# A change to a kernel

A Trainium2 kernel in raw Bass. Each change is traced through the code before it is run; then its result is given, and at the end why.

## The inputs

From the reference program:

~~~python
kernel_name = 'mk_flamingo_gated_d2_seqx_r8_37bc33'
~~~

The reference program's inputs, by name, type and shape:

~~~text
x: float32 [2, 512, 128]
ctx_768: float32 [2, 154, 96]
g_xattn: float32 [2]
g_ffn: float32 [2]
L0_xattn_Wq: float32 [128, 128]
L0_xattn_bq: float32 [128]
L0_xattn_Wk: float32 [96, 128]
L0_xattn_bk: float32 [128]
L0_xattn_Wv: float32 [96, 128]
L0_xattn_bv: float32 [128]
L0_xattn_W1: float32 [128, 256]
L0_xattn_b1: float32 [256]
L0_xattn_W2: float32 [256, 128]
L0_xattn_b2: float32 [128]
L0_ffn_w_gate: int32 [384, 128]
L0_ffn_w_up: int32 [384, 128]
L0_ffn_w_down: int32 [128, 384]
L1_xattn_Wq: float32 [128, 128]
L1_xattn_bq: float32 [128]
L1_xattn_Wk: float32 [96, 128]
L1_xattn_bk: float32 [128]
L1_xattn_Wv: float32 [96, 128]
L1_xattn_bv: float32 [128]
L1_xattn_Wo: float32 [128, 128]
L1_xattn_bo: float32 [128]
L1_ffn_Ws: float32 [128, 8]
L1_ffn_bs: float32 [8]
L1_ffn_Wg: float32 [8, 128, 344]
L1_ffn_Wu: float32 [8, 128, 344]
L1_ffn_Wd: float32 [8, 344, 128]
~~~

## The kernel

This version passes the check below. Parts that the changes do not touch are left out, as marked.

~~~python
import concourse.bass as bass
from concourse import mybir
from contextlib import ExitStack
import numpy as np
F32 = mybir.dt.float32
F32R = mybir.dt.float32r
I32 = mybir.dt.int32
U32 = mybir.dt.uint32
ALU = mybir.AluOpType
ACT = mybir.ActivationFunctionType
AX = mybir.AxisListType
B, T, D = 2, 512, 128
QT = T // 128
S, C = 154, 96
H, DH = 16, 8
G, J = 4, 4
SM = 128
SR = S - SM
KB = 160
HID = 2 * D
FH = 384
E, EF = 8, 344
FT = 3
EW = E * EF
PAD = FT * 128 - EF
SCALE = DH ** -0.5
CLAMP = 10000.0
FLOOR = 80.0
DEQ = 1.0 / 127.0
EPS = 1e-5
A_BANK, E_BANK, PV_BANK, TR_BANK, G_BANK = (0, 1), (2, 3), 4, 5, (6, 7)
def units():
    return [(l, b, j) for l in range(2) for b in range(B) for j in range(J)]
SKEW = {
    "tensor": {},
    "vector": {"shift": -1.6, "share": 1.0, "values": -3.0, "up": 0.5, "down": 1.5},
    "scalar": {"shift": 0.5, "values": 1.2},
    "gpsimd": {},
}
EXPERTS = 21.8
CHAIN = 2.2
def schedule():
    first = {(0, 0): 0, (0, 1): 4, (1, 0): 12, (1, 1): 16}
    out = []
    def put(at, *steps, every=CHAIN):
        for n, step in enumerate(steps):
            out.append((at + n * every, step))
    put(-30, ("norm", 0, 0), ("normed", 0, 0), ("turn", 0, 0), ("query", 0, 0))
    put(2.5, ("norm", 0, 1), ("normed", 0, 1), ("turn", 0, 1), ("query", 0, 1))
    for u, (l, b, j) in enumerate(units()):
        slot = 8 * (first[l, b] + j)
        put(slot, *[("scan", u, k) for k in range(2 * QT)], every=1)
        put(slot + 8 + 1.5, ("shift", u))
        put(slot + 16 + 0.1, *[("exps", u, t) for t in range(5)], every=1)
        put(slot + 24 + 2.1, ("values", u))
        put(slot + 32 + 5.1, ("share", u))
    for b in range(B):
        put(8 * (first[0, b] + 8) - 1.7, ("join", 0, b), ("mlp_up", b, 0), ("mlp_up", b, 1), ("mlp_down", b),
            ("norm", 1, b), ("normed", 1, b), ("turn", 1, b), ("ffn_up", b, 0), ("ffn_up", b, 1),
            ("ffn_up", b, 2), ("ffn_down", b), ("norm", 2, b), ("normed", 2, b), ("turn", 2, b), ("query", 1, b))
        put(8 * (first[1, b] + 8) - 1.7, ("join", 1, b), ("out_proj", b), ("norm", 3, b), ("normed", 3, b),
            ("turn", 3, b), ("route", b))
    put(8 * 9.8, *[("split", n) for n in range(2 * E)], every=3.5)
    for b in range(B):
        for e in range(E):
            at = 8 * EXPERTS + 8 * (b * E + e)
            for f in range(FT):
                put(at + 8 * f / 3, ("up", e, b, f))
            put(at + 9, ("down", e, b))
    return out
def ordered(timed, engine):
    skew = SKEW[engine]
    return [step for _, step in sorted(timed, key=lambda x: x[0] + skew.get(x[1][0], 0))]
def turns(steps, users):
    out, n = {}, 0
    for step in steps:
        if step[0] in users:
            out[step] = n
            n += users[step[0]]
    return out
def flamingo(nc, a, out):
    TIMED = schedule()
    STEPS = ordered(TIMED, "tensor")
    UNITS = units()
    SETUP = [("keys", 0), ("values_in", 0), ("values_in", 1), ("keys", 1)]
    g_turn = turns(SETUP + STEPS, {"keys": 1, "values_in": 1, "query": 1, "mlp_up": 1, "mlp_down": 1,
                                   "ffn_up": 2, "ffn_down": 1, "out_proj": 1, "route": 1, "down": 1})
    tr_turn = turns(STEPS, {"shift": 1, "share": 1, "join": 1, "turn": 1})
    norm_no = turns(STEPS, {"norm": 1})
    join_no = turns(STEPS, {"join": 1})
    ctx = ExitStack()
    with ctx:
        def sb(name, shape, dt=F32):
            return ctx.enter_context(nc.sbuf_tensor(name, shape, dt))
        def sem(name):
            return ctx.enter_context(nc.semaphore(name))
        x = sb("x", [128, B * QT, D])
        xn = sb("xn", [128, B, QT, D])
        xt = sb("xt", [128, B, T])
        x_hi = sb("x_hi", [128, B, T], F32R)
        x_lo = sb("x_lo", [128, B, T], F32R)
        qk_hi = sb("qk_hi", [128, B, T])
        qk_lo = sb("qk_lo", [128, B, T])
        q_st = [sb("q_st0", [128, B, J, T], F32R), sb("q_st1", [128, B, J, T], F32R)]
# ... lines 105 to 109 left out
        pv = sb("pv", [128, 2, T])
        o_tok = sb("o_tok", [128, B, QT, D])
        o_t = sb("o_t", [128, T])
        hid = sb("hid", [128, 3, T])
        sg = sb("sg", [128, T])
# ... lines 115 to 127 left out
        ident = sb("ident", [128, 128])
        iota = sb("iota", [128, E])
        bs = sb("bs", [128, E])
        ws = sb("ws", [128, E])
        raw = sb("raw", [128, 4, EF])
        f_int = raw[:].rearrange("p n f -> p (n f)")[:, 0:3 * FH].bitcast(I32).rearrange("p (n f) -> p n f", n=3)
        eg_hi = sb("eg_hi", [128, EW + PAD], F32R)
        eu_hi = sb("eu_hi", [128, EW + PAD], F32R)
        ed = sb("ed", [128, E, FT, D])
        room = [st[:].rearrange("p a b c -> p (a b c)") for st in (k_st[0], q_st[0])]
        eg_lo, eu_lo = room[0][:, 0:EW + PAD], room[1][:, 0:EW + PAD]
        hidden = [[hid[:, f, :] for f in range(FT)], [qk_lo[:, 0, :], qk_lo[:, 1, :], sg[:]]]
        gate_in = sb("gate_in", [128, 4])
        gate = sb("gate", [128, 4])
        stats = sb("stats", [128, B, QT, 6])
# ... lines 143 to 155 left out
        comb = sb("comb", [128, B, QT, E])
        ps = ctx.enter_context(nc.psum_tensor("ps", [128, 8, 512], F32))
        KW = B * KB
# ... lines 159 to 162 left out
        ld_ctx, ld_q, ld_const = (sem(n) for n in ("ld_ctx", "ld_q", "ld_const"))
        ld_x = [sem(f"ld_x{b}") for b in range(B)]
        ld_mlp, ld_ffn, ld_moe, ld_gate = (sem(n) for n in ("ld_mlp", "ld_ffn", "ld_moe", "ld_gate"))
        ld_ed = sem("ld_ed")
        ld_raw = [sem(f"ld_raw{n}") for n in range(4)]
        zeroed = sem("zeroed")
        zeroed_rest = sem("zeroed_rest")
# ... lines 170 to 176 left out
        a_full, a_read = sem("a_full"), sem("a_read")
        e_full, e_read = sem("e_full"), sem("e_read")
        pv_full, pv_read = sem("pv_full"), sem("pv_read")
        tr_full, tr_read = sem("tr_full"), sem("tr_read")
        g_full = [sem("g_full0"), sem("g_full1")]
        g_read = [sem("g_read0"), sem("g_read1")]
        q_hi_done = sem("q_hi_done")
        q_in = [sem(f"q_in{n}") for n in range(2 * B)]
# ... lines 185 to 192 left out
        routed = sem("routed")
        chain = sem("chain")
        pool_chain = sem("pool_chain")
        split_hi, split_lo = sem("split_hi"), sem("split_lo")
        eg_full, eu_full = sem("eg_full"), sem("eu_full")
        e_silu, e_hid = sem("e_silu"), sem("e_hid")
        stored = sem("stored")
        def g_bank(turn):
            return ps[:, G_BANK[turn % 2], :]
        def wait_g_free(eng, turn):
            if turn >= 2:
                eng.wait_ge(g_read[turn % 2], turn // 2)
        def wait_g_full(eng, turn):
            eng.wait_ge(g_full[turn % 2], turn // 2 + 1)
        def wait_g_read(eng, turn):
            eng.wait_ge(g_read[turn % 2], turn // 2 + 1)
        tr = ps[:, TR_BANK, :]
        def expert_halves(n):
            w, e = n // E, n % E
            hi, lo = (eg_hi[:], eg_lo) if w == 0 else (eu_hi[:], eu_lo)
            return hi[:, e * EF:(e + 1) * EF], lo[:, e * EF:(e + 1) * EF]
        def stack_keys(engine, l, j):
            for first, to, width in ((0, 0, SM), (SM, G * SM, 32)):
                keys = k_rows[l][:, j, :].rearrange("p (b c) -> p b c", b=B)[:, :, first:first + width]
                last = engine.tensor_tensor(
                    k_st[l][:, j, :, to:to + G * width].rearrange("p b (g c) -> p b g c", g=G),
                    keys.unsqueeze(2).broadcast_to([128, B, G, width]),
                    head_mask[:].unsqueeze(1).unsqueeze(3).broadcast_to([128, B, G, width]), ALU.mult)
            return last
        LAST = len(UNITS)
        block = ctx.enter_context(nc.Block())
        @block.sync
        def _(sp):
            sp.dma_start(x[:, 0:QT, :], a["x"][0]).then_inc(ld_x[0], 16)
            sp.dma_start(ctx_t[0:C, :, 0:S], a["ctx_t"]).then_inc(ld_ctx, 16)
            sp.dma_start(wk[:, :, :], a["wk"]).then_inc(ld_ctx, 16)
            sp.dma_start(wv[:, :, :], a["wv"]).then_inc(ld_ctx, 16)
            sp.dma_start(x[:, QT:2 * QT, :], a["x"][1]).then_inc(ld_x[1], 16)
            def load_keys(l):
                wait_g_read(sp, g_turn[("keys", l)])
                for r, src in enumerate((k_hi[l], k_hi[l], k_lo[l])):
                    sp.dma_start(k_rows[l][32 * r:32 * r + 32, :, :], src).then_inc(k_in[l], 16)
            load_keys(0)
            weights = [(w, e) for w in range(2) for e in range(E)]
            def load_raw(n):
                w, e = weights[n]
                sp.dma_start(raw[:, n % 4, :], a[("eg", "eu")[w]][e]).then_inc(ld_raw[n % 4], 16)
            for step in STEPS:
                if step[0] == "split":
                    n = step[1]
                    if n == 0:
                        sp.wait_ge(w_ready, 2)
                        for m in range(3):
                            load_raw(m)
                        sp.dma_start(ed[:], a["ed"]).then_inc(ld_ed, 16)
                    if n + 3 < len(weights):
                        if n >= 1:
                            sp.wait_ge(split_lo, n)
                        load_raw(n + 3)
                if step[0] == "query":
                    _, l, b = step
                    wait_g_read(sp, g_turn[step])
                    for r, src in enumerate((qk_hi, qk_lo, qk_hi)):
                        sp.dma_start(q_st[l][32 * r:32 * r + 32, b, :, :].bitcast(F32), src[:, b, :])\
                            .then_inc(q_in[l * B + b], 16)
                    if (l, b) == (0, 0):
                        load_keys(1)
            for b in range(B):
                wait_g_read(sp, g_turn[("down", E - 1, b)])
                sp.dma_start(out[b], x[:, b * QT:(b + 1) * QT, :]).then_inc(stored, 16)
            sp.wait_ge(stored, 16 * B)
        @block.gpsimd
        def _(pool):
            nc.gpsimd.memset(v_rest[:].bitcast(U32), 0).then_inc(zeroed_rest, 1)
            pool.wait_ge(zeroed_rest, 1)
            nc.gpsimd.memset(q_st[0][96:128, 1, :, :].bitcast(U32), 0).then_inc(zeroed_rest, 1)
            pool.wait_ge(zeroed_rest, 2)
            nc.gpsimd.memset(q_st[1][96:128, :, :, :].bitcast(U32), 0).then_inc(zeroed_rest, 1)
            links = [0]
            def link(ins):
                links[0] += 1
                ins.then_inc(pool_chain, 1)
                pool.wait_ge(pool_chain, links[0])
            pool.wait_ge(ld_const, 48)
            pool.wait_ge(rows_one, 1)
            pool.wait_ge(zeroed_rest, 3)
            for step in ordered(TIMED, "gpsimd"):
                if step[0] == "norm":
                    _, i, b = step
                    pool.wait_ge(var_done, norm_no[step] + 1)
                    link(nc.gpsimd.tensor_scalar(rstd[:, b, :], mv[:, b, :, 1], EPS, None, ALU.add))
                    nc.gpsimd.tensor_tensor(rstd[:, b, :], rstd[:, b, :], mhalf[:], ALU.pow).then_inc(rstd_done, 1)
                if step[0] == "normed":
                    _, i, b = step
                    if i in (0, 2):
                        pool.wait_ge(xn_done, norm_no[("norm", i, b)] + 1)
                        pool.wait_ge(w_ready, 1)
                        xb = x[:, b * QT:(b + 1) * QT, :]
                        nc.gpsimd.tensor_tensor(xb, xb, bias_out[:, i // 2:i // 2 + 1, :].broadcast_to([128, QT, D]),
                                                ALU.add).then_inc(biased, 1)
                    if (i, b) == (0, 1):
                        pool.wait_ge(k_in[1], 16 * 3)
                        pool.wait_ge(rows_one, 1)
                        for j in range(J):
                            stack_keys(nc.gpsimd, 1, j).then_inc(k_ready[1], 1)
                if step[0] == "split":
                    n = step[1]
                    pool.wait_ge(split_hi, n + 1)
                    if n == 0:
                        pool.wait_ge(e_full, 5 * B * J)
                        nc.gpsimd.memset(eg_lo[:, EW:].bitcast(U32), 0)
                        link(nc.gpsimd.memset(eu_lo[:, EW:].bitcast(U32), 0))
                    hi, lo = expert_halves(n)
                    nc.gpsimd.tensor_tensor(lo, raw[:, n % 4, 0:lo.shape[1]], hi.bitcast(F32), ALU.subtract)\
                        .then_inc(split_lo, 1)
        @block.scalar
        def _(act):
            act.dma_start(ident[:], a["ident"]).then_inc(ld_const, 16)
            act.dma_start(head_mask[:], a["head_mask"]).then_inc(ld_const, 16)
            act.dma_start(is_rest[:], a["is_rest"]).then_inc(ld_const, 16)
# ... lines 313 to 334 left out
            for step in ordered(TIMED, "scalar"):
# ... lines 336 to 365 left out
                elif kind == "join":
                    n = join_no[step]
                    act.wait_ge(tr_full, tr_turn[step] + 1)
                    if n >= 1:
# ... lines 370 to 372 left out
                        else:
                            wait_g_full(act, g_turn[("out_proj", before[2])])
                    nc.scalar.copy(o_t[:], tr).then_inc(tr_read, 1)
                elif kind == "turn":
                    _, i, b = step
                    act.wait_ge(tr_full, tr_turn[step] + 1)
                    nc.scalar.copy(xt[:, b, :], tr).then_inc(tr_read, 1)
                    if i == 3:
                        act.wait_ge(tr_read, tr_turn[step] + 1)
                        nc.scalar.copy(x_hi[:, b, :], xt[:, b, :]).then_inc(halves_hi, 1)
                elif kind == "mlp_up":
                    _, b, f = step
                    turn = g_turn[step]
                    wait_g_full(act, turn)
                    if b:
                        wait_g_full(act, g_turn[("ffn_down", b - 1)])
                    nc.scalar.activation(hid[:, f, :], g_bank(turn), ACT.Relu, bias=b1[:, f:f + 1])\
                        .then_inc(g_read[turn % 2], 1)
                elif kind == "ffn_up":
                    _, b, f = step
                    turn = g_turn[step]
                    wait_g_full(act, turn)
                    if ups:
                        wait_g_read(act, last_up + 1)
                    nc.scalar.activation(sg[:], g_bank(turn), ACT.Silu).then_inc(g_read[turn % 2], 1)
                    last_up = turn
                    ups += 1
# ... lines 400 to 403 left out
                elif kind == "split":
                    n = step[1]
                    act.wait_ge(ld_raw[n % 4], 16 * (n // 4 + 1))
                    hi, _ = expert_halves(n)
                    nc.scalar.copy(hi, raw[:, n % 4, 0:hi.shape[1]]).then_inc(split_hi, 1)
                elif kind == "up":
                    _, e, b, f = step
                    n = (b * E + e) * FT + f
                    act.wait_ge(eg_full, n + 1)
                    if n >= 2:
                        act.wait_ge(e_hid, n - 1)
                    else:
                        act.wait_ge(q_in[2 * B - 1], 16 * 3)
                    nc.scalar.activation(qk_hi[:, n % 2, :], ps[:, A_BANK[n % 2], :], ACT.Silu).then_inc(e_silu, 1)
        @block.vector
        def _(dve):
            links = [0]
            def link(ins):
                links[0] += 1
                ins.then_inc(chain, 1)
                dve.wait_ge(chain, links[0])
            nc.vector.memset(mhalf[:], -0.5)
# ... lines 426 to 434 left out
            last.then_inc(rows_one, 1)
            nc.vector.memset(q_st[0][96:128, 0, :, :].bitcast(U32), 0)
            nc.vector.memset(v_main[:], 1.0).then_inc(zeroed, 1)
            nc.vector.memset(eg_hi[:, EW:].bitcast(U32), 0)
            nc.vector.memset(eu_hi[:, EW:].bitcast(U32), 0).then_inc(zeroed, 1)
            dve.wait_ge(ld_q, 32)
            nc.vector.tensor_scalar(wq[:], wq[:], SCALE, None, ALU.mult)
            nc.vector.tensor_scalar(bq[:], bq[:], SCALE, None, ALU.mult)
# ... lines 443 to 446 left out
            for step in SETUP:
                turn = g_turn[step]
                wait_g_full(dve, turn)
                if step[0] == "keys":
                    l = step[1]
                    dve.wait_ge(k_hi_done, l + 1)
                    nc.vector.tensor_tensor(k_lo[l].bitcast(F32R), g_bank(turn)[:, 0:KW], k_hi[l],
                                            ALU.subtract).then_inc(g_read[turn % 2], 1)
                else:
                    b = step[1]
                    if b == 0:
                        dve.wait_ge(zeroed, 1)
                        dve.wait_ge(zeroed_rest, 3)
                        dve.wait_ge(ld_const, 48)
# ... lines 461 to 476 left out
            def stack_layer_0():
                dve.wait_ge(ld_const, 48)
                dve.wait_ge(k_in[0], 16 * 3)
                dve.wait_ge(rows_one, 1)
                for j in range(J):
                    stack_keys(nc.vector, 0, j).then_inc(k_ready[0], 1)
                dve.wait_ge(ld_ffn, 16)
                nc.vector.tensor_scalar(f_w[:], f_int, DEQ, None, ALU.mult).then_inc(w_ready, 1)
            for step in ordered(TIMED, "vector"):
# ... lines 486 to 573 left out
                elif kind == "ffn_up":
# ... lines 575 to 578 left out
                    nc.vector.tensor_tensor(hid[:, f, :], sg[:], g_bank(turn + 1), ALU.mult)\
                        .then_inc(g_read[(turn + 1) % 2], 1)
                elif kind == "route":
                    b = step[1]
# ... lines 583 to 587 left out
                    nc.vector.tensor_tensor(logit[:], bank, bs[:].unsqueeze(1).broadcast_to([128, QT, E]),
                                            ALU.add).then_inc(g_read[turn % 2], 1)
                    wait_g_read(dve, turn)
                    for q in range(QT):
# ... lines 592 to 609 left out
                    nc.vector.tensor_tensor(comb[:, b, :, :], pick[:, 0, :, :], pick[:, 1, :, :], ALU.add)\
                        .then_inc(routed, 1)
                elif kind == "up":
                    _, e, b, f = step
                    n = (b * E + e) * FT + f
                    dve.wait_ge(e_silu, n + 1)
                    dve.wait_ge(eu_full, n + 1)
                    i = b * E + e
                    if i >= 2 and f == 0:
                        wait_g_full(dve, g_turn[("down", (i - 2) % E, (i - 2) // E)])
                    if i == 0:
                        wait_g_full(dve, g_turn[("ffn_down", B - 1)])
                    if i == 1:
                        dve.wait_ge(q_in[2 * B - 1], 16 * 3)
                    nc.vector.tensor_tensor(hidden[i % 2][f], qk_hi[:, n % 2, :], ps[:, E_BANK[n % 2], :], ALU.mult)\
                        .then_inc(e_hid, 1)
                elif kind == "down":
                    _, e, b = step
                    turn = g_turn[step]
                    wait_g_full(dve, turn)
                    if e:
                        wait_g_read(dve, g_turn[("down", e - 1, b)])
                    else:
                        dve.wait_ge(routed, b + 1)
                    for q in range(QT):
                        xb = x[:, b * QT + q, :]
                        last = nc.vector.scalar_tensor_tensor(xb, g_bank(turn)[:, q * D:(q + 1) * D],
                                                              comb[:, b, q, e:e + 1], xb, ALU.mult, ALU.add)
                    last.then_inc(g_read[turn % 2], 1)
        @block.tensor
        def _(pe):
            def mm(o, lhsT, rhs, start=True, stop=True):
                return nc.tensor.matmul(o, lhsT, rhs, start=start, stop=stop, skip_group_check=True)
            pe.wait_ge(ctx_ready, 1)
            for step in SETUP:
# ... lines 645 to 649 left out
                else:
                    b = step[1]
                    mm(bank[:, 0:2 * D], ctx_t[:, b, 0:SM], wv[:].rearrange("c l d -> c (l d)"))
                    last = mm(bank[:, 2 * D:4 * D], ctx_r[:, b, :, :].rearrange("c g k -> c (g k)"),
                              wv[:].rearrange("c l d -> c (l d)"))
                last.then_inc(g_full[turn % 2], 1)
            pe.wait_ge(ld_const, 48)
            for step in ordered(TIMED, "tensor"):
                kind = step[0]
                if kind == "turn":
# ... lines 660 to 662 left out
                    if turn:
                        pe.wait_ge(tr_read, turn)
                    for q in range(QT):
                        last = nc.tensor.transpose(tr[:, q * 128:(q + 1) * 128], xn[:, b, q, :], ident[:])
                    last.then_inc(tr_full, 1)
                elif kind == "query":
                    _, l, b = step
# ... lines 670 to 765 left out
                elif kind == "out_proj":
# ... lines 767 to 771 left out
                    for q in range(QT):
                        last = mm(g_bank(turn)[:, q * D:(q + 1) * D], o_t[:, q * 128:(q + 1) * 128], wo[:])
                    last.then_inc(g_full[turn % 2], 1)
                elif kind == "ffn_up":
                    _, b, f = step
                    turn = g_turn[step]
                    if f == 0:
                        pe.wait_ge(w_ready, 2)
                        pe.wait_ge(tr_read, tr_turn[("turn", 1, b)] + 1)
                    for n in range(2):
                        wait_g_free(pe, turn + n)
                        mm(g_bank(turn + n), f_w[:, n, f * 128:(f + 1) * 128], xt[:, b, :])\
                            .then_inc(g_full[(turn + n) % 2], 1)
                elif kind == "ffn_down":
                    b = step[1]
                    turn = g_turn[step]
                    for f in range(3):
                        wait_g_read(pe, g_turn[("ffn_up", b, f)] + 1)
                    wait_g_free(pe, turn)
                    for q in range(QT):
                        for f in range(3):
                            last = mm(g_bank(turn)[:, q * D:(q + 1) * D], hid[:, f, q * 128:(q + 1) * 128],
                                      f_w[:, 2, f * 128:(f + 1) * 128], start=(f == 0), stop=(f == 2))
                    last.then_inc(g_full[turn % 2], 1)
                elif kind == "route":
                    b = step[1]
                    turn = g_turn[step]
                    pe.wait_ge(tr_read, tr_turn[("turn", 3, b)] + 1)
                    wait_g_free(pe, turn)
                    for q in range(QT):
                        last = mm(g_bank(turn)[:, q * E:(q + 1) * E], xt[:, b, q * 128:(q + 1) * 128], ws[:])
                    last.then_inc(g_full[turn % 2], 1)
                elif kind == "up":
                    _, e, b, f = step
                    n = (b * E + e) * FT + f
                    if e == 0 and f == 0:
                        pe.wait_ge(halves_done, b + 1)
                        pe.wait_ge(split_lo, 2 * E)
                        pe.wait_ge(zeroed, 2)
                        if b == 0:
                            pe.wait_ge(a_read, 2 * QT * LAST)
                            pe.wait_ge(e_read, 5 * LAST)
                    first = e * EF + f * 128
                    for hi, lo, bank, full, used in ((eg_hi[:], eg_lo, A_BANK, eg_full, e_silu),
                                                     (eu_hi[:], eu_lo, E_BANK, eu_full, e_hid)):
                        if n >= 2:
                            pe.wait_ge(used, n - 1)
                        o = ps[:, bank[n % 2], :]
                        mm(o, hi[:, first:first + 128], x_hi[:, b, :], stop=False)
                        mm(o, hi[:, first:first + 128], x_lo[:, b, :], start=False, stop=False)
                        mm(o, lo[:, first:first + 128], x_hi[:, b, :], start=False).then_inc(full, 1)
                elif kind == "down":
                    _, e, b = step
                    i = b * E + e
                    turn = g_turn[step]
                    if i == 0:
                        pe.wait_ge(ld_ed, 16)
                    pe.wait_ge(e_hid, FT * (i + 1))
                    wait_g_free(pe, turn)
                    for q in range(QT):
                        o = g_bank(turn)[:, q * D:(q + 1) * D]
                        for f in range(FT):
                            last = mm(o, hidden[i % 2][f][:, q * 128:(q + 1) * 128], ed[:, e, f, :],
                                      start=(f == 0), stop=(f == FT - 1))
                    last.then_inc(g_full[turn % 2], 1)
def kernel(**inputs):
    import numpy as _np
    import concourse.bacc as _bacc
    from concourse import mybir as _mybir
    from concourse.bass_utils import run_bass_kernel_spmd as _run
    i = {k: _np.asarray(v) for k, v in inputs.items()}
    tok = lambda v: v.reshape(B, QT, 128, D).transpose(0, 2, 1, 3)
    heads = lambda v: v.reshape(-1, G, J, DH).transpose(0, 1, 3, 2).reshape(-1, D)
    row = lambda v, n=128: _np.broadcast_to(v.reshape(1, -1), (n, v.size))
    ctx_rows = lambda w, b: _np.concatenate([w, b.reshape(1, -1)], 0)
    head_mask = _np.zeros((128, G), _np.float32)
    for g in range(G):
        for r in range(3):
            head_mask[32 * r + DH * g:32 * r + DH * (g + 1), g] = 1.0
        head_mask[[96 + g, 96 + G + g], g] = -1.0
    is_rest = (_np.arange(128) % 32 < SR).astype(_np.float32).reshape(128, 1)
    down = i["L1_ffn_Wd"]
    arrays = {
        "x": tok(i["x"]),
        "ctx_t": i["ctx_768"].transpose(2, 0, 1),
        "wk": _np.stack([ctx_rows(heads(i[f"L{l}_xattn_Wk"]), heads(i[f"L{l}_xattn_bk"])) for l in range(2)], 1),
        "wv": _np.stack([ctx_rows(i[f"L{l}_xattn_Wv"], i[f"L{l}_xattn_bv"]) for l in range(2)], 1),
        "wq": _np.stack([heads(i[f"L{l}_xattn_Wq"]) for l in range(2)], 1),
        "bq": _np.stack([heads(i[f"L{l}_xattn_bq"])[0] for l in range(2)], 1),
        "is_rest": is_rest,
        "head_mask": head_mask,
        "ident": _np.eye(128, dtype=_np.float32),
        "iota": row(_np.arange(E, dtype=_np.float32)),
        "gates": row(_np.concatenate([i["g_xattn"], i["g_ffn"]])),
        "bias_out": _np.broadcast_to(_np.stack([i["L0_xattn_b2"], i["L1_xattn_bo"]])[None], (128, 2, D)),
        "w1": i["L0_xattn_W1"], "b1": i["L0_xattn_b1"].reshape(2, 128).T,
        "w2": i["L0_xattn_W2"].reshape(2, 128, D).transpose(1, 0, 2),
        "wo": i["L1_xattn_Wo"],
        "f_int": _np.stack([i["L0_ffn_w_gate"].T, i["L0_ffn_w_up"].T,
                            i["L0_ffn_w_down"].T.reshape(3, 128, D).transpose(1, 0, 2).reshape(128, FH)], 1),
        "ws": i["L1_ffn_Ws"], "bs": row(i["L1_ffn_bs"]),
        "eg": i["L1_ffn_Wg"], "eu": i["L1_ffn_Wu"],
        "ed": _np.pad(down, ((0, 0), (0, PAD), (0, 0))).reshape(E, FT, 128, D).transpose(2, 0, 1, 3),
    }
    arrays = {k: _np.ascontiguousarray(v) for k, v in arrays.items()}
    nc = _bacc.Bacc("TRN2", target_bir_lowering=False, num_devices=1)
    aps = {k: nc.dram_tensor(f"in_{k}", v.shape, _mybir.dt.from_np(v.dtype), kind="ExternalInput").ap()
           for k, v in arrays.items()}
    out = nc.dram_tensor("out", (B, 128, QT, D), _mybir.dt.float32, kind="ExternalOutput").ap()
    flamingo(nc, aps, out)
    got = _run(nc, [{f"in_{k}": v for k, v in arrays.items()}], core_ids=[0]).results[0]["out"]
    return _np.asarray(got).reshape(B, 128, QT, D).transpose(0, 2, 1, 3).reshape(B, T, D)
~~~

## The check

Each version is built for the chip and then run in the instruction-level simulator with its race detector on. The run must end, and the outputs must be finite and agree with the reference within bounds. A version can fail by a data race, a semaphore race, a deadlock, NaN or inf, wrong values, a read of memory that it has not written, or a refusal by the build. The simulator fills memory that was never written with NaN and refuses most reads of bytes that still belong to an earlier tile. The race detector takes semaphore waits and drains, with what follows from them, as order. Queue order serves between TensorE's matmuls and transposes, except in the row-tile case below; on another engine it does not order a compute instruction's write after an earlier compute instruction's read, whatever the distance. It also counts as data races, when nothing orders them, two engines on one PSUM bank and 32-partition quadrant, reads included; two matmuls from different row tiles of one tiling mode into one bank and quadrant; and two Pool instructions in which different Q7 cores both read or both write the same 16 partitions, the cores being counted from each operand's start partition. A wait on an engine's compute instruction covers its earlier compute instructions. Most reads of SBUF or PSUM bytes last written under another tensor's name are refused, padding included.

## Change 1, to the kernel above

~~~diff
--- before.py
+++ after.py
@@ -20,9 +20,11 @@
 HID = 2 * D
 FH = 384
 E, EF = 8, 344
-FT = 3
-EW = E * EF
-PAD = FT * 128 - EF
+FP = 352
+ET = E * FP // 128
+CHUNK = 384
+CHUNKS = -(-ET * 128 // CHUNK)
+RING = 4
 SCALE = DH ** -0.5
 CLAMP = 10000.0
 FLOOR = 80.0
@@ -33,11 +35,13 @@
     return [(l, b, j) for l in range(2) for b in range(B) for j in range(J)]
 SKEW = {
     "tensor": {},
-    "vector": {"shift": -1.6, "share": 1.0, "values": -3.0, "up": 0.5, "down": 1.5},
+    "vector": {"shift": -1.6, "share": 1.0, "values": -3.0, "up": 0.5},
     "scalar": {"shift": 0.5, "values": 1.2},
     "gpsimd": {},
 }
 EXPERTS = 21.8
+SPLITS = 3.0
+TILE = 3.0
 CHAIN = 2.2
 def schedule():
     first = {(0, 0): 0, (0, 1): 4, (1, 0): 12, (1, 1): 16}
@@ -60,14 +64,29 @@
             ("ffn_up", b, 2), ("ffn_down", b), ("norm", 2, b), ("normed", 2, b), ("turn", 2, b), ("query", 1, b))
         put(8 * (first[1, b] + 8) - 1.7, ("join", 1, b), ("out_proj", b), ("norm", 3, b), ("normed", 3, b),
             ("turn", 3, b), ("route", b))
-    put(8 * 9.8, *[("split", n) for n in range(2 * E)], every=3.5)
+    put(8 * 9.8, *[("split", n) for n in range(3 * CHUNKS)], every=SPLITS)
     for b in range(B):
-        for e in range(E):
-            at = 8 * EXPERTS + 8 * (b * E + e)
-            for f in range(FT):
-                put(at + 8 * f / 3, ("up", e, b, f))
-            put(at + 9, ("down", e, b))
+        put(8 * (first[1, b] + 8) - 1.7 + 6.5 * CHAIN, ("comb", b))
+    for n in range(B * ET):
+        at = 8 * EXPERTS + n * TILE
+        put(at, ("up", n))
+        put(at + TILE * 1.5, ("weigh", n))
+        put(at + TILE * 2.1, ("down", n))
+    for b in range(B):
+        put(8 * EXPERTS + ((b + 1) * ET + 3.2) * TILE, ("finish", b))
     return out
+def experts_of(t):
+    parts = []
+    for row in range(4):
+        e = hidden_block(t, row)[0]
+        if parts and parts[-1][0] == e:
+            parts[-1] = (e, parts[-1][1], 32 * row + 32)
+        else:
+            parts.append((e, 32 * row, 32 * row + 32))
+    return parts
+def hidden_block(t, row):
+    turned = (row + 1) % 4 if t % 11 == 8 else row
+    return divmod(4 * t + turned, FP // 32)
 def ordered(timed, engine):
     skew = SKEW[engine]
     return [step for _, step in sorted(timed, key=lambda x: x[0] + skew.get(x[1][0], 0))]
@@ -78,14 +97,14 @@
             out[step] = n
             n += users[step[0]]
     return out
-def flamingo(nc, a, out):
+def flamingo(nc, a, comb_rows, out):
     TIMED = schedule()
     STEPS = ordered(TIMED, "tensor")
     UNITS = units()
     SETUP = [("keys", 0), ("values_in", 0), ("values_in", 1), ("keys", 1)]
     g_turn = turns(SETUP + STEPS, {"keys": 1, "values_in": 1, "query": 1, "mlp_up": 1, "mlp_down": 1,
-                                   "ffn_up": 2, "ffn_down": 1, "out_proj": 1, "route": 1, "down": 1})
-    tr_turn = turns(STEPS, {"shift": 1, "share": 1, "join": 1, "turn": 1})
+                                   "ffn_up": 2, "ffn_down": 1, "out_proj": 1, "route": 1})
+    tr_turn = turns(STEPS, {"shift": 1, "share": 1, "join": 1, "turn": 1, "comb": 1, "finish": 1})
     norm_no = turns(STEPS, {"norm": 1})
     join_no = turns(STEPS, {"join": 1})
     ctx = ExitStack()
@@ -129,14 +148,16 @@
         iota = sb("iota", [128, E])
         bs = sb("bs", [128, E])
         ws = sb("ws", [128, E])
-        raw = sb("raw", [128, 4, EF])
+        raw = sb("raw", [128, 4, CHUNK])
         f_int = raw[:].rearrange("p n f -> p (n f)")[:, 0:3 * FH].bitcast(I32).rearrange("p (n f) -> p n f", n=3)
-        eg_hi = sb("eg_hi", [128, EW + PAD], F32R)
-        eu_hi = sb("eu_hi", [128, EW + PAD], F32R)
-        ed = sb("ed", [128, E, FT, D])
+        w_hi = [sb(name, [128, ET * 128], F32R) for name in ("eg_hi", "eu_hi", "ed_hi")]
         room = [st[:].rearrange("p a b c -> p (a b c)") for st in (k_st[0], q_st[0])]
-        eg_lo, eu_lo = room[0][:, 0:EW + PAD], room[1][:, 0:EW + PAD]
-        hidden = [[hid[:, f, :] for f in range(FT)], [qk_lo[:, 0, :], qk_lo[:, 1, :], sg[:]]]
+        comb_t = sb("comb_t", [E, B, T])
+        comb_row = q_st[1][:, 0, :, :].bitcast(F32)
+        h_silu = [t[:, 0, :, :].rearrange("p q d -> p (q d)") for t in (xn, o_tok)]
+        h_all = [hid[:, n, :] for n in range(3)] + [sg[:]]
+        h_hi = [half[:, n, :].bitcast(F32R) for half in (qk_lo, qk_hi) for n in range(2)]
+        h_lo = [q_st[1][:, 1, n, :] for n in range(RING)]
         gate_in = sb("gate_in", [128, 4])
         gate = sb("gate", [128, 4])
         stats = sb("stats", [128, B, QT, 6])
@@ -163,7 +184,6 @@
         ld_ctx, ld_q, ld_const = (sem(n) for n in ("ld_ctx", "ld_q", "ld_const"))
         ld_x = [sem(f"ld_x{b}") for b in range(B)]
         ld_mlp, ld_ffn, ld_moe, ld_gate = (sem(n) for n in ("ld_mlp", "ld_ffn", "ld_moe", "ld_gate"))
-        ld_ed = sem("ld_ed")
         ld_raw = [sem(f"ld_raw{n}") for n in range(4)]
         zeroed = sem("zeroed")
         zeroed_rest = sem("zeroed_rest")
@@ -196,6 +216,11 @@
         split_hi, split_lo = sem("split_hi"), sem("split_lo")
         eg_full, eu_full = sem("eg_full"), sem("eu_full")
         e_silu, e_hid = sem("e_silu"), sem("e_hid")
+        weighed, h_hi_done, h_lo_done = sem("weighed"), sem("h_hi_done"), sem("h_lo_done")
+        y_added = sem("y_added")
+        y_read, finished = sem("y_read"), sem("finished")
+        comb_out = sem("comb_out")
+        comb_in = [sem(f"comb_in{n}") for n in range(RING)]
         stored = sem("stored")
         def g_bank(turn):
             return ps[:, G_BANK[turn % 2], :]
@@ -207,10 +232,19 @@
         def wait_g_read(eng, turn):
             eng.wait_ge(g_read[turn % 2], turn // 2 + 1)
         tr = ps[:, TR_BANK, :]
-        def expert_halves(n):
-            w, e = n // E, n % E
-            hi, lo = (eg_hi[:], eg_lo) if w == 0 else (eu_hi[:], eu_lo)
-            return hi[:, e * EF:(e + 1) * EF], lo[:, e * EF:(e + 1) * EF]
+        def w_lo(w, first, last):
+            base = (0, 0, ET * 128)[w]
+            if w == 1 or w == 2 and first >= 6 * CHUNK:
+                return room[1][:, base - 6 * CHUNK * (w == 2) + first:base - 6 * CHUNK * (w == 2) + last]
+            return room[0][:, base + first:base + last]
+        def halves(n):
+            w, c = n // CHUNKS, n % CHUNKS
+            first, last = c * CHUNK, min((c + 1) * CHUNK, ET * 128)
+            return w_hi[w][:, first:last], w_lo(w, first, last)
+        Y_BANK = (PV_BANK, G_BANK[0])
+        G_TURNS = 1 + max(g_turn.values())
+        def last_tile_of(e):
+            return max(t for t in range(ET) if e in [part[0] for part in experts_of(t)])
         def stack_keys(engine, l, j):
             for first, to, width in ((0, 0, SM), (SM, G * SM, 32)):
                 keys = k_rows[l][:, j, :].rearrange("p (b c) -> p b c", b=B)[:, :, first:first + width]
@@ -233,10 +267,11 @@
                 for r, src in enumerate((k_hi[l], k_hi[l], k_lo[l])):
                     sp.dma_start(k_rows[l][32 * r:32 * r + 32, :, :], src).then_inc(k_in[l], 16)
             load_keys(0)
-            weights = [(w, e) for w in range(2) for e in range(E)]
             def load_raw(n):
-                w, e = weights[n]
-                sp.dma_start(raw[:, n % 4, :], a[("eg", "eu")[w]][e]).then_inc(ld_raw[n % 4], 16)
+                w, c = n // CHUNKS, n % CHUNKS
+                last = min((c + 1) * CHUNK, ET * 128)
+                sp.dma_start(raw[:, n % 4, 0:last - c * CHUNK], a["experts"][:, w, c * CHUNK:last])\
+                    .then_inc(ld_raw[n % 4], 16)
             for step in STEPS:
                 if step[0] == "split":
                     n = step[1]
@@ -244,8 +279,7 @@
                         sp.wait_ge(w_ready, 2)
                         for m in range(3):
                             load_raw(m)
-                        sp.dma_start(ed[:], a["ed"]).then_inc(ld_ed, 16)
-                    if n + 3 < len(weights):
+                    if n + 3 < 3 * CHUNKS:
                         if n >= 1:
                             sp.wait_ge(split_lo, n)
                         load_raw(n + 3)
@@ -257,8 +291,20 @@
                             .then_inc(q_in[l * B + b], 16)
                     if (l, b) == (0, 0):
                         load_keys(1)
+            sp.wait_ge(e_full, 5 * (LAST - J))
+            for n in range(B * E):
+                b, e = n // E, n % E
+                if e == 0:
+                    sp.wait_ge(tr_read, tr_turn[("comb", b)] + 1)
+                    sp.dma_start(comb_rows[b], comb_t[:, b, :]).then_inc(comb_out, 16)
+                    sp.wait_ge(comb_out, 16 * (b + 1))
+                if n >= RING:
+                    before = n - RING
+                    sp.wait_ge(weighed, before // E * ET + last_tile_of(before % E) + 1)
+                sp.dma_start(comb_row[:, n % RING, :], comb_rows[b, e:e + 1, :].broadcast_to([128, T]))\
+                    .then_inc(comb_in[n % RING], 16)
             for b in range(B):
-                wait_g_read(sp, g_turn[("down", E - 1, b)])
+                sp.wait_ge(finished, b + 1)
                 sp.dma_start(out[b], x[:, b * QT:(b + 1) * QT, :]).then_inc(stored, 16)
             sp.wait_ge(stored, 16 * B)
         @block.gpsimd
@@ -300,11 +346,23 @@
                     pool.wait_ge(split_hi, n + 1)
                     if n == 0:
                         pool.wait_ge(e_full, 5 * B * J)
-                        nc.gpsimd.memset(eg_lo[:, EW:].bitcast(U32), 0)
-                        link(nc.gpsimd.memset(eu_lo[:, EW:].bitcast(U32), 0))
-                    hi, lo = expert_halves(n)
+                    hi, lo = halves(n)
                     nc.gpsimd.tensor_tensor(lo, raw[:, n % 4, 0:lo.shape[1]], hi.bitcast(F32), ALU.subtract)\
                         .then_inc(split_lo, 1)
+                if step[0] == "weigh":
+                    n = step[1]
+                    b, t = n // ET, n % ET
+                    pool.wait_ge(e_hid, n + 1)
+                    if n:
+                        pool.wait_ge(weighed, n)
+                    for e, first, last in experts_of(t):
+                        if first:
+                            link(ins)
+                        m = b * E + e
+                        pool.wait_ge(comb_in[m % RING], 16 * (m // RING + 1))
+                        h = h_all[n % RING][first:last, :]
+                        ins = nc.gpsimd.tensor_tensor(h, h, comb_row[first:last, m % RING, :], ALU.mult)
+                    ins.then_inc(weighed, 1)
         @block.scalar
         def _(act):
             act.dma_start(ident[:], a["ident"]).then_inc(ld_const, 16)
@@ -404,17 +462,30 @@
                 elif kind == "split":
                     n = step[1]
                     act.wait_ge(ld_raw[n % 4], 16 * (n // 4 + 1))
-                    hi, _ = expert_halves(n)
+                    hi, _ = halves(n)
                     nc.scalar.copy(hi, raw[:, n % 4, 0:hi.shape[1]]).then_inc(split_hi, 1)
+                elif kind == "comb":
+                    act.wait_ge(tr_full, tr_turn[step] + 1)
+                    nc.scalar.copy(comb_t[:, step[1], :], tr[0:E, :]).then_inc(tr_read, 1)
                 elif kind == "up":
-                    _, e, b, f = step
-                    n = (b * E + e) * FT + f
+                    n = step[1]
                     act.wait_ge(eg_full, n + 1)
                     if n >= 2:
                         act.wait_ge(e_hid, n - 1)
-                    else:
+                    elif n == 0:
+                        act.wait_ge(tr_full, tr_turn[("turn", 3, 0)] + 1)
+                        act.wait_ge(tr_full, tr_turn[("join", 1, 0)] + 1)
+                    nc.scalar.activation(h_silu[n % 2], ps[:, A_BANK[n % 2], :], ACT.Silu).then_inc(e_silu, 1)
+                elif kind == "weigh":
+                    n = step[1]
+                    act.wait_ge(weighed, n + 1)
+                    if n == 0:
                         act.wait_ge(q_in[2 * B - 1], 16 * 3)
-                    nc.scalar.activation(qk_hi[:, n % 2, :], ps[:, A_BANK[n % 2], :], ACT.Silu).then_inc(e_silu, 1)
+                    nc.scalar.copy(h_hi[n % RING], h_all[n % RING]).then_inc(h_hi_done, 1)
+                elif kind == "finish":
+                    b = step[1]
+                    act.wait_ge(y_added, (b + 1) * ET)
+                    nc.scalar.copy(pv[:, b, :], ps[:, Y_BANK[b], :]).then_inc(y_read, 1)
         @block.vector
         def _(dve):
             links = [0]
@@ -435,8 +506,6 @@
             last.then_inc(rows_one, 1)
             nc.vector.memset(q_st[0][96:128, 0, :, :].bitcast(U32), 0)
             nc.vector.memset(v_main[:], 1.0).then_inc(zeroed, 1)
-            nc.vector.memset(eg_hi[:, EW:].bitcast(U32), 0)
-            nc.vector.memset(eu_hi[:, EW:].bitcast(U32), 0).then_inc(zeroed, 1)
             dve.wait_ge(ld_q, 32)
             nc.vector.tensor_scalar(wq[:], wq[:], SCALE, None, ALU.mult)
             nc.vector.tensor_scalar(bq[:], bq[:], SCALE, None, ALU.mult)
@@ -610,32 +679,25 @@
                     nc.vector.tensor_tensor(comb[:, b, :, :], pick[:, 0, :, :], pick[:, 1, :, :], ALU.add)\
                         .then_inc(routed, 1)
                 elif kind == "up":
-                    _, e, b, f = step
-                    n = (b * E + e) * FT + f
+                    n = step[1]
                     dve.wait_ge(e_silu, n + 1)
                     dve.wait_ge(eu_full, n + 1)
-                    i = b * E + e
-                    if i >= 2 and f == 0:
-                        wait_g_full(dve, g_turn[("down", (i - 2) % E, (i - 2) // E)])
-                    if i == 0:
+                    if n >= RING:
+                        dve.wait_ge(y_added, n - RING + 1)
+                    if n == 0:
                         wait_g_full(dve, g_turn[("ffn_down", B - 1)])
-                    if i == 1:
-                        dve.wait_ge(q_in[2 * B - 1], 16 * 3)
-                    nc.vector.tensor_tensor(hidden[i % 2][f], qk_hi[:, n % 2, :], ps[:, E_BANK[n % 2], :], ALU.mult)\
+                    nc.vector.tensor_tensor(h_all[n % RING], h_silu[n % 2], ps[:, E_BANK[n % 2], :], ALU.mult)\
                         .then_inc(e_hid, 1)
-                elif kind == "down":
-                    _, e, b = step
-                    turn = g_turn[step]
-                    wait_g_full(dve, turn)
-                    if e:
-                        wait_g_read(dve, g_turn[("down", e - 1, b)])
-                    else:
-                        dve.wait_ge(routed, b + 1)
-                    for q in range(QT):
-                        xb = x[:, b * QT + q, :]
-                        last = nc.vector.scalar_tensor_tensor(xb, g_bank(turn)[:, q * D:(q + 1) * D],
-                                                              comb[:, b, q, e:e + 1], xb, ALU.mult, ALU.add)
-                    last.then_inc(g_read[turn % 2], 1)
+                elif kind == "weigh":
+                    n = step[1]
+                    dve.wait_ge(h_hi_done, n + 1)
+                    nc.vector.tensor_tensor(h_lo[n % RING], h_all[n % RING], h_hi[n % RING].bitcast(F32),
+                                            ALU.subtract).then_inc(h_lo_done, 1)
+                elif kind == "finish":
+                    b = step[1]
+                    dve.wait_ge(tr_full, tr_turn[step] + 1)
+                    xb = x[:, b * QT:(b + 1) * QT, :].rearrange("p q d -> p (q d)")
+                    nc.vector.tensor_tensor(xb, xb, tr, ALU.add).then_inc(finished, 1)
         @block.tensor
         def _(pe):
             def mm(o, lhsT, rhs, start=True, stop=True):
@@ -801,39 +863,56 @@
                     for q in range(QT):
                         last = mm(g_bank(turn)[:, q * E:(q + 1) * E], xt[:, b, q * 128:(q + 1) * 128], ws[:])
                     last.then_inc(g_full[turn % 2], 1)
+                elif kind == "comb":
+                    b = step[1]
+                    turn = tr_turn[step]
+                    pe.wait_ge(routed, b + 1)
+                    pe.wait_ge(tr_read, turn)
+                    for q in range(QT):
+                        last = nc.tensor.transpose(tr[0:E, q * 128:(q + 1) * 128], comb[:, b, q, :], ident[:])
+                    last.then_inc(tr_full, 1)
                 elif kind == "up":
-                    _, e, b, f = step
-                    n = (b * E + e) * FT + f
-                    if e == 0 and f == 0:
+                    n = step[1]
+                    b, t = n // ET, n % ET
+                    if t == 0:
                         pe.wait_ge(halves_done, b + 1)
-                        pe.wait_ge(split_lo, 2 * E)
-                        pe.wait_ge(zeroed, 2)
-                        if b == 0:
-                            pe.wait_ge(a_read, 2 * QT * LAST)
-                            pe.wait_ge(e_read, 5 * LAST)
-                    first = e * EF + f * 128
-                    for hi, lo, bank, full, used in ((eg_hi[:], eg_lo, A_BANK, eg_full, e_silu),
-                                                     (eu_hi[:], eu_lo, E_BANK, eu_full, e_hid)):
+                    if n == 0:
+                        pe.wait_ge(split_lo, 3 * CHUNKS)
+                        pe.wait_ge(a_read, 2 * QT * LAST)
+                        pe.wait_ge(e_read, 5 * LAST)
+                    cols = slice(t * 128, (t + 1) * 128)
+                    for w, bank, full, used in ((0, A_BANK, eg_full, e_silu), (1, E_BANK, eu_full, e_hid)):
                         if n >= 2:
                             pe.wait_ge(used, n - 1)
                         o = ps[:, bank[n % 2], :]
-                        mm(o, hi[:, first:first + 128], x_hi[:, b, :], stop=False)
-                        mm(o, hi[:, first:first + 128], x_lo[:, b, :], start=False, stop=False)
-                        mm(o, lo[:, first:first + 128], x_hi[:, b, :], start=False).then_inc(full, 1)
+                        mm(o, w_hi[w][:, cols], x_hi[:, b, :], stop=False)
+                        mm(o, w_hi[w][:, cols], x_lo[:, b, :], start=False, stop=False)
+                        mm(o, w_lo(w, cols.start, cols.stop), x_hi[:, b, :], start=False).then_inc(full, 1)
                 elif kind == "down":
-                    _, e, b = step
-                    i = b * E + e
-                    turn = g_turn[step]
-                    if i == 0:
-                        pe.wait_ge(ld_ed, 16)
-                    pe.wait_ge(e_hid, FT * (i + 1))
-                    wait_g_free(pe, turn)
-                    for q in range(QT):
-                        o = g_bank(turn)[:, q * D:(q + 1) * D]
-                        for f in range(FT):
-                            last = mm(o, hidden[i % 2][f][:, q * 128:(q + 1) * 128], ed[:, e, f, :],
-                                      start=(f == 0), stop=(f == FT - 1))
-                    last.then_inc(g_full[turn % 2], 1)
+                    n = step[1]
+                    b, t = n // ET, n % ET
+                    if n == 0:
+                        pe.wait_ge(pv_read, LAST)
+                    if n == ET:
+                        for turn in (G_TURNS - 2, G_TURNS - 1):
+                            wait_g_read(pe, turn)
+                    o = ps[:, Y_BANK[b], :]
+                    cols = slice(t * 128, (t + 1) * 128)
+                    pe.wait_ge(h_hi_done, n + 1)
+                    hi, lo = h_hi[n % RING], h_lo[n % RING]
+                    mm(o, w_hi[2][:, cols], hi, start=(t == 0), stop=False)
+                    mm(o, w_lo(2, cols.start, cols.stop), hi, start=False, stop=False)
+                    pe.wait_ge(h_lo_done, n + 1)
+                    mm(o, w_hi[2][:, cols], lo, start=False, stop=(t == ET - 1)).then_inc(y_added, 1)
+                elif kind == "finish":
+                    b = step[1]
+                    turn = tr_turn[step]
+                    pe.wait_ge(y_read, b + 1)
+                    pe.wait_ge(tr_read, turn)
+                    for q in range(QT):
+                        last = nc.tensor.transpose(tr[:, q * 128:(q + 1) * 128], pv[:, b, q * 128:(q + 1) * 128],
+                                                   ident[:])
+                    last.then_inc(tr_full, 1)
 def kernel(**inputs):
     import numpy as _np
     import concourse.bacc as _bacc
@@ -850,7 +929,10 @@
             head_mask[32 * r + DH * g:32 * r + DH * (g + 1), g] = 1.0
         head_mask[[96 + g, 96 + G + g], g] = -1.0
     is_rest = (_np.arange(128) % 32 < SR).astype(_np.float32).reshape(128, 1)
-    down = i["L1_ffn_Wd"]
+    order = [hidden_block(t, r) for t in range(ET) for r in range(4)]
+    def tiles(w):
+        blocks = _np.pad(w, ((0, 0), (0, 0), (0, FP - EF))).reshape(E, D, FP // 32, 32)
+        return _np.stack([blocks[e, :, n, :] for e, n in order], 1).reshape(D, ET * 128)
     arrays = {
         "x": tok(i["x"]),
         "ctx_t": i["ctx_768"].transpose(2, 0, 1),
@@ -870,14 +952,16 @@
         "f_int": _np.stack([i["L0_ffn_w_gate"].T, i["L0_ffn_w_up"].T,
                             i["L0_ffn_w_down"].T.reshape(3, 128, D).transpose(1, 0, 2).reshape(128, FH)], 1),
         "ws": i["L1_ffn_Ws"], "bs": row(i["L1_ffn_bs"]),
-        "eg": i["L1_ffn_Wg"], "eu": i["L1_ffn_Wu"],
-        "ed": _np.pad(down, ((0, 0), (0, PAD), (0, 0))).reshape(E, FT, 128, D).transpose(2, 0, 1, 3),
+        "experts": _np.stack([tiles(i["L1_ffn_Wg"]), tiles(i["L1_ffn_Wu"]),
+                              tiles(i["L1_ffn_Wd"].transpose(0, 2, 1)).reshape(D, ET, 128)
+                              .transpose(2, 1, 0).reshape(128, ET * D)], 1),
     }
     arrays = {k: _np.ascontiguousarray(v) for k, v in arrays.items()}
     nc = _bacc.Bacc("TRN2", target_bir_lowering=False, num_devices=1)
     aps = {k: nc.dram_tensor(f"in_{k}", v.shape, _mybir.dt.from_np(v.dtype), kind="ExternalInput").ap()
            for k, v in arrays.items()}
     out = nc.dram_tensor("out", (B, 128, QT, D), _mybir.dt.float32, kind="ExternalOutput").ap()
-    flamingo(nc, aps, out)
+    comb_rows = nc.dram_tensor("comb_rows", (B, E, T), _mybir.dt.float32, kind="Internal").ap()
+    flamingo(nc, aps, comb_rows, out)
     got = _run(nc, [{f"in_{k}": v for k, v in arrays.items()}], core_ids=[0]).results[0]["out"]
     return _np.asarray(got).reshape(B, 128, QT, D).transpose(0, 2, 1, 3).reshape(B, T, D)
~~~

### Trace

1. The hunks, in order.
 - Constants: `FT`, `EW`, `PAD` go. FP=352, ET=8·352/128=22, CHUNK=384, CHUNKS=ceil(2816/384)=8, RING=4.
 - Schedule: 24 splits; `comb`, `up`, `weigh`, `down` and `finish` steps; 44 tiles.
 - `hidden_block` and `experts_of` map tile rows to experts.
 - Turn maps: `down` leaves g_turn; `comb` and `finish` join tr_turn with one turn each.
 - Buffers: raw widened, three `w_hi`, `comb_t`, and views on q_st[1], xn, o_tok, hid, sg, qk_lo, qk_hi.
 - Semaphores weighed, h_hi_done, h_lo_done, y_added, y_read, finished, comb_out, comb_in[4].
 - `w_lo`/`halves`, Y_BANK=(4, 6), G_TURNS.
 - SP: chunk loads, DRAM bounce of comb, broadcast rows, store after `finished`.
 - Pool weigh; ScalarE comb, up, weigh, finish; VectorE up, weigh, finish; PE comb, up, down, finish.
 - Host: array `experts` [128, 3, 2816] and DRAM tensor comb_rows.

2. Do the low halves fit? room[0] is k_st[0], J·B·640=5120 words if its shape follows `stack_keys`; room[1] is q_st[0], 2·4·512=4096. w=0 takes room[0] 0..2816. w=2 below column 2304 takes 2816..5120, exactly full. w=2 from 2304 takes room[1] 2816..3328, above w=1's 0..2816. The border 2304=18·128 falls on a tile edge and on a chunk edge, so `w_lo(2, cols.start, cols.stop)` finds what `halves` wrote. Pool's first write waits `e_full` 40, all layer-0 units.

3. Raw ring. Split 0 loads slots 0, 1, 2 after `w_ready` 2, then slot 3. Split 10 waits `split_lo` 10 and loads chunk 13 into slot 1, whose chunk 9 is finished. Last load: chunk 23, columns 2688..2816, width 128. Each ld_raw count is reached only by its own load. PE waits `split_lo` 24. Nothing wrong here.

4. Partition starts in weigh. Tile 2 has blocks 8..11: expert 0 on 0..96, expert 1 on 96..128. Tile 5: experts 1 and 2 split at 64. Tile 8 rotated is 33, 34, 35, 32: expert 3 on 0..96, expert 2 on 96..128. Tile 19: 77, 78, 79, 76, experts 7 and 6. Host `order` uses the same function, so columns agree across gate, up and down. Pool parts are separated by `link(ins)`, tiles by `pool.wait_ge(weighed, n)`; both operands are in SBUF, which GpSimd can reach.

5. Broadcast ring: can SP overwrite a row still in use? m=4 waits weighed 3, tile 2 being the last of expert 0. m=6 waits last_tile_of(2)+1=9, m=8 waits 14, m=11 waits 22. Expert 7's tile 21 gives 22 for m=15's row: 22+22=44 is not needed, since m=15 waits on m=11, expert 3, 22+11=33. `comb_in` waits are 16·(m//4+1), and no later load is in flight when an earlier value is awaited. The overlay on q_st[1] batch 0 starts after e_full 60, twelve units, which includes (1,0,3). The DRAM bounce waits `comb_out` before rows are read.

6. Ring of h. VectorE up(n) waits `y_added` n-3, so down(n-4) is complete and with it the readers of h_all, h_hi and h_lo in that slot. up(4) needs y_added 1. ScalarE weigh(n) inherits that through e_hid and weighed; VectorE weigh inherits it through h_hi_done. hid and sg are covered by the wait for ffn_down(1), since that step waited for the up-product reads. h_silu on xn and o_tok batch 0 waits tr_full of turn(3,0) and join(1,0). q_st[1] batch 1 is free once PE up(0) has been reached behind all scores.

7. Does the interleaved queue order block? PE: up(0) 174.4, up(1) 177.4, values(15) 178.1, up(2) 180.4, down(0) 180.7, share(14) 181.1. down(0) needs VectorE weigh(0) at 178.9, ScalarE weigh(0), Pool weigh(0), VectorE up(0) at 174.9 and comb(0) at 172.6: all earlier keys. `pe.wait_ge(pv_read, LAST)` depends on omitted lines, where the pv reader sits; no judgement is made there. comb(1) at 204.6 precedes tile 22's weigh at 244.9. No cycle in what is printed.

8. Banks. Bank 4 accumulates Y for b=0 with start only at t==0, 66 matmuls. Bank 6 for b=1 waits the last two g turns. Only route(1) and its predecessor hold those, and both are read by VectorE. ScalarE copies bank 4 after y_added 22 and bank 6 after 44. down(22) at 246.7 writes bank 6 while ScalarE may read bank 4, a different bank.

9. The transpose bank at the end. PE comb waits `tr_read` ≥ turn, and its reader increments: `nc.scalar.copy(comb_t[:, step[1], :], tr[0:E, :]).then_inc(tr_read, 1)`. The convention is one tr_read per turn. What happens for finish? tr_turn gives finish(0) turn T, T being the number of all shift, share, join, turn and comb steps; finish keys are 174.4+25.2·3=250.0 and 316.0, behind everything else, so finish(1) has turn T+1.

10. finish(0): PE waits y_read 1 and `pe.wait_ge(tr_read, turn)` with value T. The T earlier readers supply it. It transposes and raises tr_full to T+1. VectorE waits tr_full T+1 and runs `nc.vector.tensor_tensor(xb, xb, tr, ALU.add).then_inc(finished, 1)`. That raises `finished` to 1; tr_read stays T. ScalarE's finish raises only y_read.

11. finish(1): PE passes y_read 2 after y_added 44, then waits tr_read ≥ T+1. Could another increment supply it? By 316.0 no step using tr remains, and the printed comb, join and turn copies add one each. Shift and share readers are partly omitted, but an extra increment there would let earlier turns' waits pass early; the count is one per turn throughout, as `wait_ge(tr_read, tr_turn[...]+1)` assumes. So PE never issues the last transposes.

12. Consequences: VectorE finish(1) waits tr_full T+2 for ever, `finished` stops at 1, SP stores out[0] and then waits `finished` 2 for ever. The run cannot end, on any schedule.

13. Remaining places. Transposes of comb give [8, 128] outputs in tr[0:E], legal. Space: w_hi 8448 words against 8656 before, raw +160, comb_t +1024, so about 3.9 KB more; the total cannot be formed. The pv overwrite in finish is behind y_added, hence behind share(15).

14. Weighing: the data rings appear ordered, and no certain earlier fault was found. The missing tr_read increment for finish(0) is certain and stops the last batch. The forecast is a deadlock at PE's second finish step.

Verdict before the run: it deadlocks (chance of passing: 4 in 100).

### Result

The version deadlocked.

~~~text
DeadlockException: Deadlock detected!
simulate(): machine quiescent with 14 timeline(s) still parked — deadlock:
  Core 0: PE is stuck at I-3818 (Matmult, kernel.py:913): tr_read (Sem131) is 46 and must be >= 47. Everything found on this core that adds to it has run; DVE I-1839 (TensorTensor, kernel.py:628) is the last in program order.
  Core 0: ACT is stuck at I-3828 (EventSemaphore, just after kernel.py:488): barrier_Pool_Activation_PE_DVE_SP_release (Sem97) is 0 and must be >= 1. PL I-3837 (EventSemaphore) would add 4, but comes 1 instruction after I-3836, where PL is stuck.
  Core 0: SP is stuck at I-164 (DMACopy, kernel.py:308): finished (Sem167) is 1 and must be >= 2. DVE I-2131 (TensorTensor, kernel.py:700) would add 1, but DVE is stuck at it.
  Core 0: PL is stuck at I-3836 (EventSemaphore, just after kernel.py:364): barrier_Pool_Activation_PE_DVE_SP_gather (Sem96) is 1 and must be >= 4. PE I-3829 (Drain, just after kernel.py:913) would add 1, but comes 5 instructions after I-
~~~

## Trying a fix

Steps 9 to 12 found this fault: PE's 46 against 47 on `tr_read` is finish(1) waiting for finish(0)'s reader, which raises only `finished`; SP's 1 against 2 follows. That reader must count in `tr_read`, restoring one increment per turn; SP can wait on the same count.

~~~diff
--- before.py
+++ after.py
@@ -219,5 +219,5 @@
         weighed, h_hi_done, h_lo_done = sem("weighed"), sem("h_hi_done"), sem("h_lo_done")
         y_added = sem("y_added")
-        y_read, finished = sem("y_read"), sem("finished")
+        y_read = sem("y_read")
         comb_out = sem("comb_out")
         comb_in = [sem(f"comb_in{n}") for n in range(RING)]
@@ -305,5 +305,5 @@
                     .then_inc(comb_in[n % RING], 16)
             for b in range(B):
-                sp.wait_ge(finished, b + 1)
+                sp.wait_ge(tr_read, tr_turn[("finish", b)] + 1)
                 sp.dma_start(out[b], x[:, b * QT:(b + 1) * QT, :]).then_inc(stored, 16)
             sp.wait_ge(stored, 16 * B)
@@ -698,5 +698,5 @@
                     dve.wait_ge(tr_full, tr_turn[step] + 1)
                     xb = x[:, b * QT:(b + 1) * QT, :].rearrange("p q d -> p (q d)")
-                    nc.vector.tensor_tensor(xb, xb, tr, ALU.add).then_inc(finished, 1)
+                    nc.vector.tensor_tensor(xb, xb, tr, ALU.add).then_inc(tr_read, 1)
         @block.tensor
         def _(pe):
~~~

finish(0) now brings `tr_read` to 47, so PE issues the last transposes and finish(1) brings it to 48; SP waits for 47 and 48 before its two stores. The 48th increment follows PE's wait for the 47th, so the counts cannot mix. No buffer grows. The risk left is a race or wrong values in the new expert path that the deadlock hid; the rings were recounted as ordered, so a pass is likely. Chance of passing: 80 in 100.

The patched version passed the check.

The run confirms the cause: with the patch PE passes its last wait, both batches are stored and the values agree; the patched version was not run on a chip. The patch cures the fault: the bank's real reader pays its turn. It adds no order beyond what the change meant and gives up nothing of it. Another place was PE's finish step, which for the second batch could wait on `finished` in place of `tr_read`. No run tested the hunks singly.

## Why change 1 failed

The rule comes from the code: PE waits for the turn's own number, so the reader of each turn that another turn follows must add one to the same semaphore. Before the change, the printed readers of `join` and `turn` did so, and those of shift and share, left out, likely did; the experts' sums went through the G banks under `g_read`.

A chip would hang too, since no instruction supplies the missing increment; the Trainium skill's page on debugging hangs lists unsatisfiable semaphore waits as a cause.

The trace in hindsight. The forecast was right, and by the true cause. Steps 9 to 12 decided it; their T is 46, as the message confirms, and SP's stop is as step 12 says.

Step 9 is false in "behind everything else" for finish(0): its key is 250.0, while up(26) has 252.4 and down(43) 309.7. What holds is that it is behind all the other earlier users of the transpose bank, the last being comb(1) at 204.6, which is all the argument needs.

Step 11's one increment per shift and share turn, and step 7's pv reader, rested on omitted lines. The message's count agrees with the first; PE reaching finish(1) settles the second. No second fault was named, and the patched version's pass shows that none was hidden from the check.

To carry over. When a new step joins a turn counter such as `tr_turn`, check that its reader raises the same semaphore that the next turn's writer waits on, and count the last two turns by hand.
